# A change to a kernel

A Trainium2 kernel in raw Bass. Each change is traced through the code before it is run; then its result is given, and at the end why.

## The inputs

From the reference program:

~~~python
kernel_name = 'mk_audio_tower_d1_tok_audfeat1024_r4_acee5c'
~~~

The reference program's inputs, by name, type and shape:

~~~text
x: float32 [128, 125, 256]
L0_tok_Wv: float32 [256, 256]
L0_tok_bv: float32 [256]
L0_tok_Wo: float32 [256, 256]
L0_tok_bo: float32 [256]
L0_tok_decay_w: float32 [32]
L0_attn_log_dt: float32 [256]
L0_attn_log_A_real: float32 [256, 32]
L0_attn_A_imag: float32 [256, 32]
L0_attn_C: float32 [256, 32, 2]
L0_attn_D: float32 [256]
L0_ffn_rW1: float32 [256, 1024]
L0_ffn_rb1: float32 [1024]
L0_ffn_rW2: float32 [1024, 1024]
L0_ffn_rb2: float32 [1024]
L0_ffn_rW3: float32 [1024, 8]
L0_ffn_rb3: float32 [8]
L0_ffn_eW1: float32 [8, 256, 1024]
L0_ffn_eb1: float32 [8, 1024]
L0_ffn_eW2: float32 [8, 1024, 256]
L0_ffn_eb2: float32 [8, 256]
~~~

## The kernel

This version passes the check below. Parts that the changes do not touch are left out, as marked.

~~~python
from contextlib import ExitStack
import concourse.bass as bass
from concourse import mybir
F32 = mybir.dt.float32
F32R = mybir.dt.float32r
BF16 = mybir.dt.bfloat16
I32 = mybir.dt.int32
ALU = mybir.AluOpType
ACT = mybir.ActivationFunctionType
AX = mybir.AxisListType.X
P = 128
B, TIN, C = 128, 125, 256
# ... lines 13 to 15 left out
CC = C // P
HID = 1024
HC = HID // P
E = 8
CAP = int(T / E * 1.25)
SL = E * CAP
HSL = SL // 2
# ... lines 23 to 26 left out
PAIRS = B // 2
STEP = 4
TURNS = PAIRS // STEP
LPAD = 256
# ... lines 31 to 39 left out
def wait(eng, sem, value):
    if isinstance(value, int) and value <= 0:
        return
    eng.wait_ge(sem, value)
def wait_apart(eng, sem, value, passed):
    wait(eng, sem, value)
    if not isinstance(value, int):
        eng.sem_inc(passed, 1)
class Chain:
    def __init__(self, eng, sem, base=0):
        self.eng, self.sem, self.base, self.n = eng, sem, base, 0
# ... lines 51 to 58 left out
    pe.matmul(out, w_hi, x_hi, start=start, stop=False)
    pe.matmul(out, w_hi, x_lo, start=False, stop=False)
    return pe.matmul(out, w_lo, x_hi, start=False, stop=stop)
# ... lines 62 to 80 left out
def phase_tokens(nc, A, scratch, xn):
    h1_dram, kern_dram, taps_dram = scratch["h1"], scratch["kern"], scratch["taps"]
    with ExitStack() as ctx:
        def sb(name, shape, dt=F32):
            return ctx.enter_context(nc.sbuf_tensor(name, shape, dt))
        def sem(name):
            return ctx.enter_context(nc.semaphore(name))
# ... lines 88 to 93 left out
        conv = sb("conv", [TIN, T])
# ... lines 95 to 101 left out
        PART = 32
        sel_f32 = sb("sel_f32", [2 * PART, T])
        sel = sb("sel", [2 * PART, T], F32R)
        bias = sb("bias", [2 * PART, 2, C], F32R)
# ... lines 106 to 110 left out
        h1 = sb("h1", [T, STEP, 2, C])
        stats = sb("stats", [T, 2 * STEP, 6])
        mv = sb("mv", [T, 2 * STEP, 2])
        var = sb("var", [T, 2 * STEP])
        rstd = sb("rstd", [T, 2 * STEP])
        newton = sb("newton", [T, 2 * STEP])
        shift = sb("shift", [T, 2 * STEP])
# ... lines 118 to 160 left out
        x_loaded = [sem(f"x_loaded{k}") for k in range(STEP)]
        h1_stored = [sem(f"h1_stored{k}") for k in range(STEP)]
        conv_done = sem("conv_done")
        s_hi_ready = sem("s_hi_ready")
        s_lo_ready = sem("s_lo_ready")
        proj_done = sem("proj_done")
        h1_ready = sem("h1_ready")
        stats_done = sem("stats_done")
# ... lines 169 to 176 stand in the diff
        def load_x(sp, u, k):
            for t in (slice(0, 112), slice(112, TIN)):
                sp.dma_start(x_in[t, k], A["x"][bass.ds(2 * u, 2), t].rearrange("b t c -> t b c"))\
                  .then_inc(x_loaded[k], 16)
        block = ctx.enter_context(nc.Block())
        @block.sync
        def _(sp):
            sp.dma_start(wo[:], A["L0_tok_Wo"].rearrange("(k p) n -> p k n", p=P)).then_inc(weights_in, 16)
            sp.dma_start(wv[:], A["L0_tok_Wv"].rearrange("(k p) n -> p k n", p=P)).then_inc(weights_in, 16)
            sp.dma_start(bo_row[:], A["L0_tok_bo"].rearrange("(a n) -> a n", a=1)).then_inc(weights_in, 16)
            sp.dma_start(tap_all[:], bass.AP(A["L0_tok_decay_w"].tensor, 0, [[0, P], [1, TAPS]]))\
              .then_inc(weights_in, 16)
# ... lines 189 to 202 stand in the diff
            turn(TURNS - 1, load=False)
            turn(TURNS, load=False)
            for k in range(STEP):
                sp.wait_ge(h1_stored[k], 16 * TURNS)
            sp.wait_ge(kern_out, 16)
        @block.gpsimd
        def _(pool):
# ... lines 210 to 278 left out
            for c in range(CC):
                last = pool.tensor_tensor(kern[:, c, 127:128], kern[:, c, 127:128], d_skip[:, c:c + 1], ALU.add)
# ... lines 281 to 284 left out
        def _(act):
            act.dma_start(bv[:], A["L0_tok_bv"].rearrange("(c p) -> p c", p=P),
                          allow_slow_non_contiguous=True).then_inc(weights_in, 16)
            act.wait_ge(consts_made, 1)
            act.dma_start(tap_row[0:1, TIN - TAPS:TIN], A["L0_tok_decay_w"].rearrange("(a n) -> a n", a=1))\
# ... lines 290 to 293 left out
            act.dma_start(conv_rev[:], bass.AP(taps_dram.tensor, 0, [[1, TIN], [1, T]])).then_inc(conv_in, 16)
            act.dma_start(logs[:, 0:2], A["L0_attn_log_dt"].rearrange("(c p) -> p c", p=P),
                          allow_slow_non_contiguous=True).then_inc(modes_in, 16)
            act.dma_start(logs[:, 2:2 + CC * NM].rearrange("p (c n) -> p c n", c=CC),
                          A["L0_attn_log_A_real"].rearrange("(c p) n -> p c n", p=P)).then_inc(modes_in, 16)
            act.dma_start(a_im[:], A["L0_attn_A_imag"].rearrange("(c p) n -> p c n", p=P)).then_inc(modes_in, 16)
            act.dma_start(c_in[:], A["L0_attn_C"].rearrange("(c p) n r -> p c n r", p=P)).then_inc(modes_in, 16)
# ... lines 301 to 323 stand in the diff
            act.wait_ge(angles_ready, 1)
            act.activation(g["sin"][:], g["yi"][:], ACT.Sin).then_inc(sines_ready, 1)
            act.activation(g["cos"][:], g["t"][:], ACT.Sin).then_inc(sines_ready, 1)
            turn(1, norm=False)
            with act.Fori(2, TURNS) as i:
                turn(i)
            turn(TURNS, conv=False)
            turn(TURNS + 1, conv=False, proj=False)
        @block.vector
        def _(dve):
# ... lines 334 to 344 left out
            dve.tensor_copy(conv[:], conv_rev[:, ::-1]).then_inc(weights_ready, 1)
# ... lines 346 to 352 left out
            for j in range(2):
                low = slice(PART, 2 * PART)
                ins = dve.tensor_tensor(bias[low, j], ps_b[low, 0:C], bias[low, j].bitcast(F32), ALU.subtract)
            ins.then_inc(weights_ready, 1)
            def modes():
# ... lines 358 to 379 left out
                ch.step(dve.tensor_tensor(m["den"], m["den"], m["u"], ALU.add))
# ... lines 381 to 386 left out
                ch.step(dve.tensor_scalar(m["mag"], m["zr"], -1.0, None, ALU.add))
                ch.step(dve.tensor_tensor(m["den"], m["mag"], m["ir"], ALU.mult))
                ch.step(dve.tensor_tensor(m["t"], m["zi"], m["ii"], ALU.mult))
                ch.step(dve.tensor_tensor(m["den"], m["den"], m["t"], ALU.subtract))
                ch.step(dve.tensor_tensor(m["u"], m["mag"], m["ii"], ALU.mult))
                ch.step(dve.tensor_tensor(m["t"], m["zi"], m["ir"], ALU.mult))
                ch.step(dve.tensor_tensor(m["u"], m["u"], m["t"], ALU.add))
# ... lines 394 to 397 left out
                ch.step(dve.tensor_tensor(m["cr"], m["cr"], m["t"], ALU.subtract))
                ch.step(dve.tensor_scalar(m["cr"], m["cr"], 2.0, None, ALU.mult))
                ch.step(dve.tensor_tensor(m["ci"], m["den"], c_im, ALU.mult))
# ... lines 401 to 443 stand in the diff
            pe.wait_ge(weights_in, 80)
            for m in range(CC):
                for e in range(CC):
# ... lines 447 to 453 left out
                for m in range(CC):
                    last = pe.matmul(ps_w[d][:, 0:C], wv[:, m, d * P:(d + 1) * P], woT[:, m, :],
                                     start=(m == 0), stop=(m == CC - 1))
# ... lines 457 to 464 stand in the diff
                        for j in range(2):
                            for c in range(CC):
                                n = (j * CC + c) * T
# ... lines 468 to 474 stand in the diff
                        pe.matmul(ps_h[k][0:T, :], sel[:], bias[:].rearrange("p b c -> p (b c)"), start=True, stop=False)
                        for j in range(2):
                            for c in range(CC):
# ... lines 478 to 482 left out
            turn(0, proj=False)
            turn(1)
            with pe.Fori(2, TURNS) as i:
                turn(i)
            turn(TURNS, conv_=False)
def phase_states(nc, A, scratch, xn, raw):
    CH = 4
    UNITS = 8
    TURNS_B = C // (CH * UNITS)
    LD = 2
    SLOTS = UNITS // LD
    kern_dram, y_dram = scratch["kern"], scratch["y"]
    with ExitStack() as ctx:
        rows_in = ctx.enter_context(nc.sbuf_tensor("rows_in", [T, UNITS * CH, P], F32))
# ... lines 497 to 504 left out
        passed_dve = ctx.enter_context(nc.semaphore("b_passed_dve"))
        block = ctx.enter_context(nc.Block())
        def store_y(eng, half):
            c = slice(half * P, (half + 1) * P)
            for n in range(4):
                b = slice(n * B // 4, (n + 1) * B // 4)
                eng.dma_start(y_dram[:, b, c], xn[:, b, c]).then_inc(y_stored, 16)
        @block.sync
        def _(sp):
            def turn(i):
                for s in range(SLOTS):
                    wait(sp, toep_ready, (i - 1) * SLOTS + s + 1)
                    h = (i * UNITS + s * LD) * CH
                    rows = bass.AP(kern_dram.tensor, h * LPAD, [[1, T], [LPAD, LD * CH], [1, P]])
                    sp.dma_start(rows_in[:, s * LD * CH:(s + 1) * LD * CH, :], rows)\
                      .then_inc(toep_loaded[s], 16)
# ... lines 521 to 523 left out
            sp.dma_start(raw["w1"][:], A["L0_ffn_rW1"].rearrange("(k p) n -> p k n", p=P)).then_inc(raw_in, 16)
            sp.dma_start(raw["w2"][:], A["L0_ffn_rW2"].rearrange("(k p) n -> p k n", p=P)).then_inc(raw_in, 16)
# ... lines 526 to 530 left out
        def _(dve):
            def turn(i):
                for s in range(SLOTS):
                    dve.wait_ge(toep_loaded[s], 16 * (i + 1))
                    wait_apart(dve, y_done, (i - 1) * UNITS + (s + 1) * LD, passed_dve)
                    h = slice(s * LD * CH, (s + 1) * LD * CH)
                    dve.tensor_copy(toep[:, h, :], rows_in[:, h, T - 1::-1]).then_inc(toep_ready, 1)
# ... lines 538 to 542 left out
            def turn(i):
                for n in range(UNITS):
                    if n % LD == 0:
                        pe.wait_ge(toep_ready, i * SLOTS + n // LD + 1)
                    wait(pe, y_ready, (i - 1) * UNITS + n + 1)
                    for c in range(CH):
                        h = (i * UNITS + n) * CH + c
                        last = pe.matmul(ps[n][0:T, c, :], toep[:, n * CH + c, :], xn[:, :, bass.ds(h, 1)].rearrange("p b o -> p (b o)"),
                                         start=True, stop=True)
                    last.then_inc(y_done, 1)
# ... lines 553 to 557 left out
            def turn(i):
                for n in range(UNITS):
                    h = (i * UNITS + n) * CH
                    act.wait_ge(y_done, i * UNITS + n + 1)
                    act.copy(xn[:, :, bass.ds(h, CH)], ps[n][0:T].rearrange("p h b -> p b h")).then_inc(y_ready, 1)
# ... lines 563 to 569 left out
def phase_router(nc, A, scratch, w, raw, place, gate):
# ... lines 571 to 574 left out
    with ExitStack() as ctx:
        def sb(name, shape, dt=F32, side="left"):
            return ctx.enter_context(nc.sbuf_tensor(name, shape, dt, side=side))
        def sem(name):
            return ctx.enter_context(nc.semaphore(name))
        h1 = sb("c_h1", [T, GB, C])
# ... lines 581 to 585 left out
        stats = sb("c_stats", [T, GB, 6])
        mv = sb("c_mv", [T, GB, 2])
        var = sb("c_var", [T, GB])
        rstd = sb("c_rstd", [T, GB])
        newton = sb("c_newton", [T, GB])
        shift = sb("c_shift", [T, GB])
# ... lines 592 to 604 left out
        first = sb("first", [T, GB, E])
# ... lines 606 to 611 left out
        rows = sb("rows", [P, CC, E, GB, CAP])
# ... lines 613 to 622 left out
        stats_done = sem("c_stats_done")
        aggr_done = sem("c_aggr_done")
        prep_chain = sem("prep_chain")
        norm_ready = sem("c_norm_ready")
        norm_done = sem("c_norm_done")
# ... lines 628 to 651 left out
        passed_dve = sem("c_passed_dve")
        passed_pe = sem("c_passed_pe")
        small_in = sem("small_in")
        hi_done = sem("router_hi_done")
        w1_ready = sem("w1_ready")
        w2_ready = sem("w2_ready")
# ... lines 658 to 661 left out
        TILES = 2 * NT
        ROUTE_STEPS = 19
        PIECES = GB * CC
# ... lines 665 to 670 stand in the diff
            turn(1)
            with eng.Fori(2, NG - 1) as g:
                turn(g)
# ... lines 674 to 676 left out
        def _(sp):
            def load(g):
                wait(sp, h2_ready, g)
                sp.dma_start(h1[:], h1_dram[:, bass.ds(g * GB, GB), :]).then_inc(h1_in, 16)
                sp.dma_start(y[:], y_dram[:, bass.ds(g * GB, GB), :]).then_inc(y_in, 16)
            def store_h2(g):
                wait(sp, h2_ready, g + 1)
                sp.dma_start(h2_dram[:, bass.ds(g * GB, GB), :], h2[:]).then_inc(h2_stored, 16)
            def store_rows(g):
                wait(sp, rows_copied, PIECES * (g + 1))
                sp.dma_start(rows_dram[:, :, bass.ds(g * GB * CAP, GB * CAP)],
                             rows[:].rearrange("p c e b s -> p (c e) (b s)")).then_inc(rows_stored, 16)
            load(0)
            sp.dma_start(raw3[:], A["L0_ffn_rW3"].rearrange("(k p) n -> p k n", p=P)).then_inc(small_in, 16)
# ... lines 691 to 693 left out
            sp.dma_start(w["rb3"][:], bass.AP(A["L0_ffn_rb3"].tensor, 0, [[0, P], [1, E]])).then_inc(small_in, 16)
# ... lines 695 to 698 left out
            def turn(g):
                store_rows(g - 1)
                store_h2(g + 1)
                load(g + 2)
# ... lines 703 to 712 left out
        def _(pool):
# ... lines 714 to 719 left out
            pool.affine_select(out=w["earlier"][:], in_=w["earlier"][:], compare_op=ALU.is_gt, fill=0.0, base=0,
                               pattern=[[1, T]], channel_multiplier=-1).then_inc(consts_ready, 1)
            pool.iota(w["rank"][:], pattern=[[0, GB], [-1, E]], base=E, channel_multiplier=0,
# ... lines 723 to 728 stand in the diff
                wait(act, norm_ready, g + 1)
                wait(act, rest_ready, g)
                wait(act, xT_done, g)
                for b in range(GB):
                    act.activation(x2[:, b], h2[:, b], ACT.Identity, bias=shift[:, b:b + 1], scale=rstd[:, b:b + 1])\
                       .then_inc(norm_done, 1)
            def copy_xT(g):
                wait(act, xT_done, g + 1)
                for c in range(CC):
                    act.copy(xT_hi[:, c], ps_x[c][:, 0:GT]).then_inc(xT_hi_ready, 1)
            def relus(g, layer, tiles):
                bias = w["rb1"] if layer == 0 else w["rb2"]
                for t in tiles:
# ... lines 742 to 744 left out
                    act.activation(relu[:, t % RELU], ps_m[t % MM][:, 0:GT], ACT.Relu,
                                   bias=bias[:, t:t + 1]).then_inc(relu_done, 1)
            def copy_logT(g):
                wait(act, logT_done, g + 1)
                act.copy(logT[:], ps_l[0:2 * E, 0:GT]).then_inc(logT_copied, 1)
# ... lines 750 to 758 left out
            def part0(g):
                wait(act, rows_done, g)
                wait(act, norm_done, GB * (g + 1))
                act.copy(x2_part[0][:], x2[:]).then_inc(part0_ready, 1)
            def part1(g):
                wait(act, rest_ready, g + 1)
                act.copy(x2_part[1][:], x2_rest[:]).then_inc(part1_ready, 1)
            def turn(g, route=True, prep=True):
                relus(g, 0, range(NT))
                if route:
                    copy_logT(g - 1)
                relus(g, 1, [0])
                if route:
                    exps(g - 1)
                relus(g, 1, [1, 2, 3])
                if route:
                    copy_rows(g - 1)
                part0(g)
                relus(g, 1, [4])
                if prep:
                    norm(g + 1)
                part1(g)
                relus(g, 1, [5])
                if prep:
                    copy_xT(g + 1)
# ... lines 784 to 794 stand in the diff
                act.wait_ge(w1_ready, 1)
            def after():
                copy_logT(NG - 1)
# ... lines 798 to 801 left out
        def _(dve):
            def stats_of(g):
# ... lines 804 to 806 left out
                wait(dve, norm_done, GB * g)
                dve.tensor_tensor(h2[:], h1[:], y[:], ALU.add).then_inc(h2_ready, 1)
                wait(dve, h2_ready, g + 1)
                for b in range(GB):
                    dve.bn_stats(stats[:, b, :], h2[:, b]).then_inc(stats_done, 1)
                wait_apart(dve, stats_done, GB * (g + 1), passed_dve)
                for b in range(GB):
                    dve.bn_aggr(mv[:, b, :], stats[:, b, :]).then_inc(aggr_done, 1)
                wait(dve, aggr_done, GB * (g + 1))
                ch = Chain(dve, prep_chain, g * RSTD_STEPS)
                rstd_steps(ch, dve, mv[:, :, 1], var[:], rstd[:], newton[:])
                dve.scalar_tensor_tensor(shift[:], mv[:, :, 0], -1.0, rstd[:], ALU.mult, ALU.mult)\
                   .then_inc(norm_ready, 1)
# ... lines 820 to 835 left out
            def rest_of_x2(g):
                wait(dve, part0_ready, g + 1)
                wait(dve, part2_ready, g)
                dve.tensor_tensor(x2_rest[:], x2[:], x2_part[0][:], ALU.subtract).then_inc(rest_ready, 1)
            def part2(g):
                wait(dve, part1_ready, g + 1)
                dve.tensor_tensor(x2_part[2][:], x2_rest[:], x2_part[1][:], ALU.subtract).then_inc(part2_ready, 1)
# ... lines 843 to 850 left out
            def choose(g):
                ch = Chain(dve, route_chain, g * ROUTE_STEPS)
                wait(dve, logit_done, g + 1)
                bias = w["rb3"][0:T, :].rearrange("p (o e) -> p o e", o=1).to_broadcast((T, GB, E))
# ... lines 855 to 857 left out
                dve.tensor_tensor(logit[:], logit[:], over_e(m1), ALU.subtract).then_inc(exp_ready, 1)
# ... lines 859 to 870 left out
            def slots(g):
                at = place[:, bass.ds(g * GB * E, GB * E)]
                wait(dve, pos_done, g + 1)
                dve.tensor_scalar(key[:], chosen[:], -1000.0, 1000.0, ALU.mult, ALU.add).then_inc(route_chain, 1)
# ... lines 875 to 882 left out
            def turn(g, route=True, prep=True):
                splits(g, 0, range(NT))
                splits(g, 1, [0])
                if route:
                    choose(g - 1)
                splits(g, 1, [1])
                if prep:
                    stats_of(g + 1)
                splits(g, 1, [2])
                if route:
                    slots(g - 1)
                splits(g, 1, [3])
                rest_of_x2(g)
                splits(g, 1, [4])
                part2(g)
                splits(g, 1, [5])
                if prep:
                    split_xT(g + 1)
                splits(g, 1, [6, 7])
            def before():
                dve.wait_ge(hi_done, 1)
# ... lines 904 to 918 stand in the diff
                dve.wait_ge(consts_ready, 4)
            def after():
                choose(NG - 1)
# ... lines 922 to 924 left out
        def _(pe):
            def transpose_x2(g):
                wait(pe, norm_done, GB * (g + 1))
# ... lines 928 to 934 left out
            def layer(g, n_layer, tiles):
                w_hi, w_lo = (w["w1_hi"], w["w1_lo"]) if n_layer == 0 else (w["w2_hi"], w["w2_lo"])
                x_hi, x_lo = (xT_hi, xT_lo) if n_layer == 0 else (a1_hi, a1_lo)
                chunks = CC if n_layer == 0 else HC
# ... lines 939 to 977 left out
            def turn(g, route=True, prep=True):
                layer(g, 0, range(NT))
                if route:
                    logits(g - 1)
                else:
                    pe.wait_ge(w2_ready, HC)
                    pe.wait_ge(w3_ready, 1)
                    pe.wait_ge(consts_ready, 4)
                layer(g, 1, [0])
                if route:
                    transpose_logits(g - 1)
                layer(g, 1, [1, 2])
                if route:
                    positions(g - 1)
                layer(g, 1, [3])
                if route:
                    gather(g - 1)
                layer(g, 1, [4, 5])
                if prep:
                    transpose_x2(g + 1)
                layer(g, 1, [6, 7])
# ... lines 999 to 1008 left out
def phase_experts(nc, A, scratch, w):
    rows_dram, out_dram = scratch["rows"], scratch["slots"]
    SPT = 4
    TPE = -(-CAP // SPT)
    MM = 4
    RELU = 4
    N = SPT * B
# ... lines 1016 to 1018 left out
    with ExitStack() as ctx:
        def sb(name, shape, dt=F32):
            return ctx.enter_context(nc.sbuf_tensor(name, shape, dt))
        def sem(name):
            return ctx.enter_context(nc.semaphore(name))
        w1_raw = sb("w1_raw", [P, CC, HID])
        w2_raw = sb("w2_raw", [P, HC, C])
        w1_hi = [sb(f"d_w1_hi{n}", [P, CC, HID], F32R) for n in range(2)]
        w1_lo = [sb(f"d_w1_lo{n}", [P, CC, HID], F32R) for n in range(2)]
        w2_hi = [sb(f"d_w2_hi{n}", [P, HC, C], F32R) for n in range(2)]
        w2_lo = [sb(f"d_w2_lo{n}", [P, HC, C], F32R) for n in range(2)]
        rows = sb("d_rows", [P, CC, B * CAP])
        x_hi = [sb(f"d_x_hi{n}", [P, CC, N], F32R) for n in range(2)]
        x_lo = [sb(f"d_x_lo{n}", [P, CC, N], F32R) for n in range(2)]
# ... lines 1033 to 1036 left out
        b1_rows = sb("b1_rows", [E * HC, P])
        b1 = sb("d_b1", [P, E * HC])
        b2 = sb("d_b2", [P, 2, C])
        ps_m = [ctx.enter_context(nc.psum_tensor(f"ps_d{n}", [P, 512], F32)) for n in range(MM)]
        ps_o = [ctx.enter_context(nc.psum_tensor(f"ps_o{n}", [P, 512], F32)) for n in range(SPT)]
# ... lines 1042 to 1044 left out
        w_in = sem("d_w_in")
        b2_in = [sem(f"b2_in{n}") for n in range(2)]
        rows_in = sem("d_rows_in")
        w_hi_done = sem("w_hi_done")
        w_ready = sem("d_w_ready")
        x_hi_done = sem("x_hi_done")
        x_ready = sem("d_x_ready")
        tile_done = sem("d_tile_done")
        relu_done = sem("d_relu_done")
        hi_ready = sem("d_hi_ready")
        lo_ready = sem("d_lo_ready")
        out_done = sem("d_out_done")
# ... lines 1057 to 1062 stand in the diff
            turn(0, first=True)
# ... lines 1064 to 1069 stand in the diff
        def _(sp):
            def load_w(e):
                wait(sp, w_ready, 2 * e)
                sp.dma_start(w1_raw[:], A["L0_ffn_eW1"][bass.ds(e, 1)].rearrange("e (k p) n -> p (e k) n", p=P))\
                  .then_inc(w_in, 16)
                sp.dma_start(w2_raw[:], A["L0_ffn_eW2"][bass.ds(e, 1)].rearrange("e (k p) n -> p (e k) n", p=P))\
                  .then_inc(w_in, 16)
            def load_b2(e, q):
                sp.dma_start(b2[:, q], A["L0_ffn_eb2"][bass.ds(e, 1)].to_broadcast((P, C))).then_inc(b2_in[q], 16)
            def load_rows(e):
                wait(sp, x_ready, TPE * e)
                sp.dma_start(rows[:], rows_dram.rearrange("p (c e) n -> p c e n", c=CC)[:, :, bass.ds(e, 1), :]
                             .rearrange("p c o n -> p c (o n)")).then_inc(rows_in, 16)
            def store(e, j):
                for r in range(slots_of(j)):
# ... lines 1085 to 1093 stand in the diff
                    for j in range(TPE):
                        if j == 0:
                            wait(sp, out_ready, (e - 1) * CAP)
                            load_b2(e, q)
                            if not (last and q == 1):
                                load_w(e + 1)
                        if not (first and q == 0 and j == 0):
                            store(*before(e, j))
                        if j == 3 and not (last and q == 1):
                            load_rows(e + 1)
            in_turns(sp, turn)
            store(E - 1, TPE - 1)
            for r in range(SPT):
                sp.wait_ge(out_stored[r], 16 * E * (TPE if r < slots_of(TPE - 1) else TPE - 1))
# ... lines 1108 to 1118 stand in the diff
                n = slots_of(j)
                if j == 0:
                    wait(pool, rows_in, 16 * (e + 1))
                wait_apart(pool, tile_done, HC * (e * TPE + j - 1), passed_pool)
                s = (q * TPE + j) % 2
                for c in range(CC):
# ... lines 1125 to 1149 stand in the diff
                    for j in range(TPE):
                        e, n = 2 * i + q, slots_of(j) * B
                        for t in range(HC):
                            m = (e * TPE + j) * HC + t
                            act.wait_ge(tile_done, m + 1)
                            wait_apart(act, lo_ready, m - RELU + 1, passed_act)
                            act.activation(relu[:, t % RELU, 0:n], ps_m[t % MM][:, 0:n], ACT.Relu,
                                           bias=b1[:, bass.ds(e * HC + t, 1)]).then_inc(relu_done, 1)
            in_turns(act, turn)
        @block.vector
        def _(dve):
            def splits(e, j, q):
                n, s = slots_of(j) * B, (q * TPE + j) % 2
                for t in range(HC):
                    m = (e * TPE + j) * HC + t
# ... lines 1165 to 1167 left out
                    dve.tensor_tensor(a_lo[s][:, t, 0:n], relu[:, t % RELU, 0:n], a_hi[s][:, t, 0:n].bitcast(F32),
                                      ALU.subtract).then_inc(lo_ready, 1)
            def add_bias(e, j, q):
                if j == 0:
                    wait(dve, b2_in[q], 16 * (e // 2 + 1) if isinstance(e, int) else 8 * (e - q) + 16)
                for r in range(slots_of(j)):
                    wait(dve, out_done, e * CAP + j * SPT + r + 1)
                    wait(dve, out_stored[r], 16 * (e * (TPE if r < slots_of(TPE - 1) else TPE - 1) + j))
                    dve.tensor_tensor(out[:, r], ps_o[r][:, 0:C], b2[:, q], ALU.add).then_inc(out_ready, 1)
            def turn(i, first=False, last=False):
                for q in range(2):
                    for j in range(TPE):
                        e = 2 * i + q
# ... lines 1181 to 1186 stand in the diff
        def _(pe):
            pe.wait_ge(b1_in, 16)
            pe.transpose(ps_m[0][:, 0:E * HC], b1_rows[:], w["ident"][0:E * HC, 0:E * HC]).then_inc(b1_done, 1)
            pe.wait_ge(b1_ready, 1)
            def layer1(e, j, q):
# ... lines 1192 to 1198 stand in the diff
                    for k in range(CC):
                        o = slice(t * P, (t + 1) * P)
                        last = matmul3(pe, ps_m[t % MM][:, 0:n], w1_hi[q][:, k, o], w1_lo[q][:, k, o],
                                       x_hi[s][:, k, 0:n], x_lo[s][:, k, 0:n], k == 0, k == CC - 1)
                    last.then_inc(tile_done, 1)
# ... lines 1204 to 1209 stand in the diff
                    if j == 0 and r >= slots_of(TPE - 1):
                        past = here - slots_of(TPE - 1) - SPT
                    wait(pe, out_ready, past + 1)
                    rows_at = slice(r * B, (r + 1) * B)
                    for k in range(HC):
                        last = matmul3(pe, ps_o[r][:, 0:C], a_hi[s][:, k, rows_at], a_lo[s][:, k, rows_at],
                                       w2_hi[q][:, k], w2_lo[q][:, k], k == 0, k == HC - 1)
                    last.then_inc(out_done, 1)
            def turn(i, first=False, last=False):
                for q in range(2):
                    for j in range(TPE):
                        e = 2 * i + q
                        layer1(e, j, q)
                        if not (first and q == 0 and j == 0):
                            layer2(*before(e, j), q if j else 1 - q)
            in_turns(pe, turn)
            layer2(E - 1, TPE - 1, 1)
def phase_combine(nc, scratch, w, place, gate, result):
# ... lines 1228 to 1230 left out
    with ExitStack() as ctx:
        def sb(name, shape, dt=F32):
            return ctx.enter_context(nc.sbuf_tensor(name, shape, dt))
        def sem(name):
            return ctx.enter_context(nc.semaphore(name))
# ... lines 1236 to 1260 left out
        def _(sp):
            def load(g, k):
                for h in range(2):
                    rows = slots_dram[h * HSL:(h + 1) * HSL, bass.ds(g * GB, GB), :].rearrange("s b c -> s (b c)")
                    sp.dma_start(slots[:, k, h], rows).then_inc(slots_in[k], 16)
                sp.dma_start(h2[:, k], h2_dram[:, bass.ds(g * GB, GB), :]).then_inc(h2_in[k], 16)
            for k in range(STEP_E):
                load(k, k)
            def turn(i, load_next=True):
                for k in range(STEP_E):
                    g = i * STEP_E + k
                    wait(sp, out_ready, 2 * (g + 1))
                    sp.dma_start(result[bass.ds(g * GB, GB)].rearrange("b t c -> t b c"), out[:, k])\
                      .then_inc(out_stored[k], 16)
                    if load_next:
                        load(g + STEP_E, k)
# ... lines 1277 to 1283 left out
            def turn(i):
                for k in range(STEP_E):
                    g = i * STEP_E + k
                    span = bass.ds(g * GB * E, GB * E)
                    wait(pool, mixT_done, g - STEP_E + 1)
                    over = (T, GB * E, CAP)
                    wait(pool, hot_done, g + 1)
                    pool.tensor_tensor(mix[:, k], hot[:, k],
                                       gate[:, span].rearrange("p (n o) -> p n o", o=1).to_broadcast(over),
                                       ALU.mult).then_inc(mix_ready, 1)
# ... lines 1294 to 1298 left out
            def turn(i, mix=True, mixing=True):
                for k in range(STEP_E):
                    if mix:
                        g = i * STEP_E + k
                        wait(pe, mix_ready, g + 1)
                        wait(pe, mixT_ready, 2 * (g - 1))
                        for h in range(2):
                            for b in range(GB):
                                at = mix_at(k, b, h)
                                last = pe.transpose(ps_t[k % 2][h][0:HSL, b * T:(b + 1) * T], at, w["ident"][0:T, 0:T])
                        last.then_inc(mixT_done, 1)
                    if mixing:
                        g = (i - 1) * STEP_E + k
                        wait(pe, mixT_ready, 2 * (g + 1))
                        wait(pe, slots_in[k], 32 * i)
                        wait(pe, out_ready, 2 * (g - 1))
                        for b in range(GB):
                            for h in range(2):
                                last = pe.matmul(ps_c[k % 2][b // 2][0:T, b % 2 * C:(b % 2 + 1) * C],
                                                 mixT[:, k, h, b * T:(b + 1) * T], slots[:, k, h, b * C:(b + 1) * C],
                                                 start=(h == 0), stop=(h == 1))
                        last.then_inc(sum_done, 1)
# ... lines 1321 to 1325 left out
            def turn(i):
                for k in range(STEP_E):
                    g = i * STEP_E + k
                    wait(act, mixT_done, g + 1)
                    wait(act, sum_done, g - STEP_E + 1)
                    for h in range(2):
                        act.copy(mixT[:, k, h], ps_t[k % 2][h][0:HSL, 0:GT]).then_inc(mixT_ready, 1)
# ... lines 1333 to 1342 left out
            def turn(i, mix=True, mixing=True, ahead=True):
                for k in range(STEP_E):
                    if mix and (ahead or k + 2 < STEP_E):
                        hot_of(i * STEP_E + k + 2, (k + 2) % STEP_E)
                    if mixing:
                        g = (i - 1) * STEP_E + k
                        dve.wait_ge(sum_done, g + 1)
                        wait(dve, h2_in[k], 16 * i)
                        wait(dve, out_stored[k], 16 * (i - 1))
                        for n in range(2):
                            dve.tensor_tensor(out[:, k, 2 * n:2 * n + 2],
                                              ps_c[k % 2][n][0:T, :].rearrange("p (b c) -> p b c", b=2),
                                              h2[:, k, 2 * n:2 * n + 2], ALU.add).then_inc(out_ready, 1)
# ... lines 1356 to 1363 left out
def build(nc, A, result):
    scratch = {
        "taps": nc.dram_tensor("taps_scratch", (1, LPAD), F32).ap(),
        "kern": nc.dram_tensor("kern_scratch", (C, LPAD), F32).ap(),
        "h1": nc.dram_tensor("h1_scratch", (T, B, C), F32).ap(),
        "y": nc.dram_tensor("y_scratch", (T, B, C), F32).ap(),
        "h2": nc.dram_tensor("h2_scratch", (T, B, C), F32).ap(),
        "rows": nc.dram_tensor("rows_scratch", (P, CC * E, B * CAP), F32).ap(),
        "slots": nc.dram_tensor("slots_scratch", (SL, B, C), F32).ap(),
    }
    with ExitStack() as ctx:
        def sb(name, shape, dt=F32):
            return ctx.enter_context(nc.sbuf_tensor(name, shape, dt))
        with nc.sbuf_tensor("xn", [T, B, C], F32) as xn:
            phase_tokens(nc, A, scratch, xn)
            raw_space = ExitStack()
            raw = {n: raw_space.enter_context(nc.sbuf_tensor(f"raw_{n}", shape, F32, side="right"))
# ... lines 1381 to 1387 left out
        with ExitStack() as router:
            def rsb(name, shape, dt=F32R):
                return router.enter_context(nc.sbuf_tensor(name, shape, dt))
            w |= {"w1_hi": rsb("w1_hi", [P, CC, HID]), "w1_lo": rsb("w1_lo", [P, CC, HID]),
                  "w2_hi": rsb("w2_hi", [P, HC, HID]), "w2_lo": rsb("w2_lo", [P, HC, HID]),
                  "w3": rsb("w3", [P, HC, 2 * E]),
                  "rb1": rsb("rb1", [P, HC], F32), "rb2": rsb("rb2", [P, HC], F32), "rb3": rsb("rb3", [P, E], F32)}
# ... lines 1395 to 1414 left out
~~~

## The check

Each version is built for the chip and then run in the instruction-level simulator with its race detector on. The run must end, and the outputs must be finite and agree with the reference within bounds. A version can fail by a data race, a semaphore race, a deadlock, NaN or inf, wrong values, a read of memory that it has not written, or a refusal by the build. The simulator fills memory that was never written with NaN and refuses most reads of bytes that still belong to an earlier tile.

## Change 1, to the kernel above

~~~diff
--- before.py
+++ after.py
@@ -169,8 +169,7 @@
         aggr_done = sem("aggr_done")
         rstd_chain = sem("rstd_chain")
         norm_ready = sem("norm_ready")
-        norm0_done = sem("norm0_done")
-        norm1_done = sem("norm1_done")
+        norm_done = sem("norm_done")
         sel_made = sem("sel_made")
         passed_act = sem("a_passed_act")
         passed_dve = sem("a_passed_dve")
@@ -189,14 +188,15 @@
             for k in range(STEP):
                 load_x(sp, k, k)
             def turn(i, load=True, store=True):
-                for k in range(STEP):
-                    if store:
+                if load:
+                    for k in range(STEP):
+                        wait(sp, conv_done, i * STEP + k + 1)
+                        load_x(sp, (i + 1) * STEP + k, k)
+                if store:
+                    for k in range(STEP):
                         v = (i - 1) * STEP + k
                         wait(sp, h1_ready, v + 1)
                         sp.dma_start(h1_dram[:, bass.ds(2 * v, 2), :], h1[:, k]).then_inc(h1_stored[k], 16)
-                    if load:
-                        wait(sp, conv_done, i * STEP + k + 1)
-                        load_x(sp, (i + 1) * STEP + k, k)
             turn(0, store=False)
             with sp.Fori(1, TURNS - 1) as i:
                 turn(i)
@@ -301,23 +301,25 @@
             act.dma_start(d_skip[:], A["L0_attn_D"].rearrange("(c p) -> p c", p=P),
                           allow_slow_non_contiguous=True).then_inc(modes_in, 16)
             def turn(i, conv=True, proj=True, norm=True):
-                for k in range(STEP):
-                    if conv:
+                if conv:
+                    for k in range(STEP):
                         u = i * STEP + k
                         act.wait_ge(conv_done, u + 1)
                         wait(act, proj_done, u - STEP + 1)
                         act.activation(s_hi[:, k], ps_s[k][:, 0:2 * CC * T], ACT.Copy).then_inc(s_hi_ready, 1)
+                for k in range(STEP):
                     if norm:
                         v = (i - 2) * STEP + k
                         wait_apart(act, norm_ready, i - 1, passed_act)
-                        n = 2 * k
-                        act.activation(xn[:, bass.ds(2 * v, 1), :].rearrange("p o c -> p (o c)"), h1[:, k, 0], ACT.Identity,
-                                       bias=shift[:, n:n + 1], scale=rstd[:, n:n + 1]).then_inc(norm0_done, 1)
+                        for j in range(2):
+                            n = 2 * k + j
+                            act.activation(xn[:, bass.ds(2 * v + j, 1), :].rearrange("p o c -> p (o c)"), h1[:, k, j],
+                                           ACT.Identity, bias=shift[:, n:n + 1], scale=rstd[:, n:n + 1])\
+                               .then_inc(norm_done, 1)
                     if proj:
                         v = (i - 1) * STEP + k
                         act.wait_ge(proj_done, v + 1)
-                        wait(act, norm0_done, v - STEP + 1)
-                        wait(act, norm1_done, v - STEP + 1)
+                        wait(act, norm_done, 2 * (v - STEP + 1))
                         wait(act, h1_stored[k], 16 * (i - 1))
                         act.copy(h1[:, k], ps_h[k][0:T, :].rearrange("p (b c) -> p b c", b=2)).then_inc(h1_ready, 1)
             turn(0, proj=False, norm=False)
@@ -401,43 +403,35 @@
                 ch.step(dve.tensor_tensor(m["t"], m["u"], c_re, ALU.mult))
                 ch.step(dve.tensor_tensor(m["ci"], m["ci"], m["t"], ALU.add))
                 dve.tensor_scalar(m["ci"], m["ci"], 2.0, None, ALU.mult).then_inc(modes_ready, 1)
-            def turn(i, conv=True, proj=True, norm=True):
-                for k in range(STEP):
-                    if conv:
+            def turn(i, conv=True, proj=True):
+                if conv:
+                    for k in range(STEP):
                         u = i * STEP + k
                         dve.wait_ge(s_hi_ready, u + 1)
                         dve.tensor_tensor(s_lo[:, k], ps_s[k][:, 0:2 * CC * T], s_hi[:, k].bitcast(F32),
                                           ALU.subtract).then_inc(s_lo_ready, 1)
-                    if norm:
-                        v = (i - 2) * STEP + k
-                        wait_apart(dve, norm_ready, i - 1, passed_dve)
-                        n = 2 * k + 1
-                        dve.tensor_scalar(xn[:, bass.ds(2 * v + 1, 1), :].rearrange("p o c -> p (o c)"), h1[:, k, 1],
-                                          rstd[:, n:n + 1], shift[:, n:n + 1], ALU.mult, ALU.add).then_inc(norm1_done, 1)
-                    if proj:
+                if proj:
+                    for k in range(STEP):
                         v = (i - 1) * STEP + k
                         dve.wait_ge(h1_ready, v + 1)
                         for j in range(2):
                             dve.bn_stats(stats[:, 2 * k + j, :], h1[:, k, j]).then_inc(stats_done, 1)
-                        wait_apart(dve, stats_done, 2 * v + 2, passed_dve)
-                        for j in range(2):
-                            dve.bn_aggr(mv[:, 2 * k + j, :], stats[:, 2 * k + j, :]).then_inc(aggr_done, 1)
-                if proj:
                     v = (i - 1) * STEP
+                    wait_apart(dve, stats_done, 2 * (v + STEP), passed_dve)
+                    for n in range(2 * STEP):
+                        dve.bn_aggr(mv[:, n, :], stats[:, n, :]).then_inc(aggr_done, 1)
                     dve.wait_ge(aggr_done, 2 * (v + STEP))
-                    wait(dve, norm0_done, v)
-                    wait(dve, norm1_done, v)
+                    wait(dve, norm_done, 2 * v)
                     ch = Chain(dve, rstd_chain, (i - 1) * RSTD_STEPS)
                     rstd_steps(ch, dve, mv[:, :, 1], var[:], rstd[:], newton[:])
                     dve.scalar_tensor_tensor(shift[:], mv[:, :, 0], -1.0, rstd[:], ALU.mult, ALU.mult)\
                        .then_inc(norm_ready, 1)
-            turn(0, proj=False, norm=False)
+            turn(0, proj=False)
             modes()
-            turn(1, norm=False)
+            turn(1)
             with dve.Fori(2, TURNS) as i:
                 turn(i)
             turn(TURNS, conv=False)
-            turn(TURNS + 1, conv=False, proj=False)
         @block.tensor
         def _(pe):
             pe.wait_ge(consts_made, 3)
@@ -457,8 +451,8 @@
             last.then_inc(w_done, 1)
             pe.wait_ge(weights_ready, 2)
             def turn(i, conv_=True, proj=True):
-                for k in range(STEP):
-                    if conv_:
+                if conv_:
+                    for k in range(STEP):
                         u = i * STEP + k
                         pe.wait_ge(x_loaded[k], 32 * (i + 1))
                         wait(pe, s_lo_ready, u - STEP + 1)
@@ -468,7 +462,8 @@
                                 last = pe.matmul(ps_s[k][:, n:n + T], x_in[:, k, j, c * P:(c + 1) * P], conv[:],
                                                  start=True, stop=True)
                         last.then_inc(conv_done, 1)
-                    if proj:
+                if proj:
+                    for k in range(STEP):
                         v = (i - 1) * STEP + k
                         wait(pe, s_lo_ready, v + 1)
                         wait(pe, h1_ready, v - STEP + 1)
@@ -665,6 +660,10 @@
         def bank_of(piece):
             n = piece % 3 * SL
             return ps_x[piece // 3][:, n:n + SL]
+        def w2_low(eng, k):
+            eng.wait_ge(hi_done, k + 2)
+            eng.tensor_tensor(w["w2_lo"][:, k], raw["w2"][:, k], w["w2_hi"][:, k].bitcast(F32), ALU.subtract)\
+               .then_inc(w2_ready, 1)
         def groups(eng, turn, before, after):
             before()
             turn(0, route=False)
@@ -723,6 +722,8 @@
                       allow_small_or_imprecise_dtypes=True).then_inc(consts_ready, 1)
             pool.iota(w["slot_no"][:], pattern=[[0, GB * E], [1, CAP]], base=0, channel_multiplier=0,
                       allow_small_or_imprecise_dtypes=True).then_inc(consts_ready, 1)
+            for k in range(3):
+                w2_low(pool, k)
         @block.scalar
         def _(act):
             def norm(g):
@@ -784,11 +785,9 @@
                 relus(g, 1, [6, 7])
             def before():
                 act.copy(w["w1_hi"][:], raw["w1"][:]).then_inc(hi_done, 1)
-                for k in range(HC // 2):
+                for k in range(HC):
                     act.copy(w["w2_hi"][:, k], raw["w2"][:, k]).then_inc(hi_done, 1)
                 norm(0)
-                for k in range(HC // 2, HC):
-                    act.copy(w["w2_hi"][:, k], raw["w2"][:, k]).then_inc(hi_done, 1)
                 copy_xT(0)
                 act.wait_ge(small_in, 64)
                 act.copy(w["w3"][:, :, 0:E], raw3[:]).then_inc(hi_done, 1)
@@ -904,15 +903,11 @@
                 dve.tensor_tensor(w["w1_lo"][:], raw["w1"][:], w["w1_hi"][:].bitcast(F32), ALU.subtract)\
                    .then_inc(w1_ready, 1)
                 stats_of(0)
-                for k in range(HC // 2):
-                    dve.wait_ge(hi_done, k + 2)
-                    dve.tensor_tensor(w["w2_lo"][:, k], raw["w2"][:, k], w["w2_hi"][:, k].bitcast(F32), ALU.subtract)\
-                       .then_inc(w2_ready, 1)
+                for k in range(3, 6):
+                    w2_low(dve, k)
                 split_xT(0)
-                for k in range(HC // 2, HC):
-                    dve.wait_ge(hi_done, k + 2)
-                    dve.tensor_tensor(w["w2_lo"][:, k], raw["w2"][:, k], w["w2_hi"][:, k].bitcast(F32), ALU.subtract)\
-                       .then_inc(w2_ready, 1)
+                for k in range(6, HC):
+                    w2_low(dve, k)
                 dve.wait_ge(hi_done, HC + 2)
                 dve.tensor_tensor(w["w3"][:, :, E:2 * E], raw3[:], w["w3"][:, :, 0:E].bitcast(F32), ALU.subtract)\
                    .then_inc(w3_ready, 1)
@@ -1057,6 +1052,8 @@
         out_ready = sem("d_out_ready")
         passed_act = sem("d_passed_act")
         passed_pool = sem("d_passed_pool")
+        first_in = [sem(f"d_first_in{n}") for n in range(CC + 1)]
+        first_hi = sem("d_first_hi")
         out_stored = [sem(f"d_out_stored{n}") for n in range(SPT)]
         block = ctx.enter_context(nc.Block())
         def in_turns(eng, turn):
@@ -1064,6 +1061,8 @@
             with eng.Fori(1, E // 2 - 1) as i:
                 turn(i)
             turn(E // 2 - 1, last=True)
+        def first_tile(c):
+            return rows[:, c].rearrange("p (b s) -> p s b", s=CAP)[:, 0:SPT, :]
         def before(e, j):
             return (e, j - 1) if j else (e - 1, TPE - 1)
         @block.sync
@@ -1085,9 +1084,11 @@
                     wait(sp, out_ready, e * CAP + j * SPT + r + 1)
                     sp.dma_start(out_dram[bass.ds(e * CAP + j * SPT + r, 1)].rearrange("o b c -> b (o c)"), out[:, r])\
                       .then_inc(out_stored[r], 16)
+            for c in range(CC):
+                sp.dma_start(w1_raw[:, c], A["L0_ffn_eW1"][0, c * P:(c + 1) * P]).then_inc(first_in[c], 16)
             sp.dma_start(b1_rows[:], A["L0_ffn_eb1"].rearrange("e (k p) -> (e k) p", p=P)).then_inc(b1_in, 16)
-            load_w(0)
             load_rows(0)
+            sp.dma_start(w2_raw[:], A["L0_ffn_eW2"][0].rearrange("(k p) n -> p k n", p=P)).then_inc(first_in[CC], 16)
             def turn(i, first=False, last=False):
                 for q in range(2):
                     e = 2 * i + q
@@ -1108,11 +1109,11 @@
         @block.gpsimd
         def _(pool):
             def split_w(e, q):
-                wait(pool, w_in, 32 * (e + 1))
+                wait(pool, w_in, 32 * e)
                 wait_apart(pool, out_done, (e - 1) * CAP, passed_pool)
                 pool.tensor_copy(w1_hi[q][:], w1_raw[:]).then_inc(w_hi_done, 1)
                 pool.tensor_copy(w2_hi[q][:], w2_raw[:]).then_inc(w_hi_done, 1)
-                wait(pool, w_hi_done, 2 * (e + 1))
+                wait(pool, w_hi_done, 2 * e)
                 pool.tensor_tensor(w1_lo[q][:], w1_raw[:], w1_hi[q][:].bitcast(F32), ALU.subtract).then_inc(w_ready, 1)
                 pool.tensor_tensor(w2_lo[q][:], w2_raw[:], w2_hi[q][:].bitcast(F32), ALU.subtract).then_inc(w_ready, 1)
             def split_x(e, j, q):
@@ -1125,25 +1126,33 @@
                     src = rows[:, c].rearrange("p (b s) -> p s b", s=CAP)[:, j * SPT:j * SPT + n, :]
                     hi = x_hi[s][:, c, 0:n * B].rearrange("p (s b) -> p s b", s=n)
                     pool.tensor_copy(hi, src).then_inc(x_hi_done, 1)
-                wait(pool, x_hi_done, CC * (e * TPE + j + 1))
+                wait(pool, x_hi_done, CC * (e * TPE + j))
                 for c in range(CC):
                     src = rows[:, c].rearrange("p (b s) -> p s b", s=CAP)[:, j * SPT:j * SPT + n, :]
                     hi = x_hi[s][:, c, 0:n * B].rearrange("p (s b) -> p s b", s=n)
                     lo = x_lo[s][:, c, 0:n * B].rearrange("p (s b) -> p s b", s=n)
                     ins = pool.tensor_tensor(lo, src, hi.bitcast(F32), ALU.subtract)
                 ins.then_inc(x_ready, 1)
-            split_w(0, 0)
             def turn(i, first=False, last=False):
                 for q in range(2):
                     for j in range(TPE):
-                        split_x(2 * i + q, j, q)
+                        if not (first and q == 0 and j == 0):
+                            split_x(2 * i + q, j, q)
                         if j == 2 and not (last and q == 1):
                             split_w(2 * i + q + 1, 1 - q)
             in_turns(pool, turn)
         @block.scalar
         def _(act):
+            for c in range(CC):
+                act.wait_ge(first_in[c], 16)
+                act.copy(w1_hi[0][:, c], w1_raw[:, c]).then_inc(first_hi, 1)
             act.wait_ge(b1_done, 1)
             act.copy(b1[:], ps_m[0][:, 0:E * HC]).then_inc(b1_ready, 1)
+            act.wait_ge(rows_in, 16)
+            for c in range(CC):
+                act.copy(x_hi[0][:, c].rearrange("p (s b) -> p s b", s=SPT), first_tile(c)).then_inc(first_hi, 1)
+            act.wait_ge(first_in[CC], 16)
+            act.copy(w2_hi[0][:], w2_raw[:]).then_inc(first_hi, 1)
             act.wait_ge(b1_ready, 1)
             def turn(i, first=False, last=False):
                 for q in range(2):
@@ -1181,6 +1190,17 @@
                         splits(e, j, q)
                         if not (first and q == 0 and j == 0):
                             add_bias(*before(e, j), q if j else 1 - q)
+            for c in range(CC):
+                dve.wait_ge(first_hi, c + 1)
+                ins = dve.tensor_tensor(w1_lo[0][:, c], w1_raw[:, c], w1_hi[0][:, c].bitcast(F32), ALU.subtract)
+            ins.then_inc(w_ready, 1)
+            for c in range(CC):
+                dve.wait_ge(first_hi, CC + c + 1)
+                ins = dve.tensor_tensor(x_lo[0][:, c].rearrange("p (s b) -> p s b", s=SPT), first_tile(c),
+                                        x_hi[0][:, c].rearrange("p (s b) -> p s b", s=SPT).bitcast(F32), ALU.subtract)
+            ins.then_inc(x_ready, 1)
+            dve.wait_ge(first_hi, 2 * CC + 1)
+            dve.tensor_tensor(w2_lo[0][:], w2_raw[:], w2_hi[0][:].bitcast(F32), ALU.subtract).then_inc(w_ready, 1)
             in_turns(dve, turn)
             add_bias(E - 1, TPE - 1, 1)
         @block.tensor
@@ -1192,7 +1212,7 @@
                 n, s = slots_of(j) * B, (q * TPE + j) % 2
                 wait(pe, x_ready, e * TPE + j + 1)
                 if j == 0:
-                    wait(pe, w_ready, 2 * (e + 1))
+                    wait(pe, w_ready, 1 if isinstance(e, int) and e == 0 else 2 * (e + 1))
                 for t in range(HC):
                     m = (e * TPE + j) * HC + t
                     wait(pe, relu_done, m - MM + 1)
@@ -1204,6 +1224,8 @@
             def layer2(e, j, q):
                 s = (q * TPE + j) % 2
                 wait(pe, lo_ready, (e * TPE + j + 1) * HC)
+                if isinstance(e, int) and e == 0 and j == 0:
+                    pe.wait_ge(w_ready, 2)
                 for r in range(slots_of(j)):
                     here = e * CAP + j * SPT + r
                     past = here - SPT if j or r >= slots_of(TPE - 1) else here - slots_of(TPE - 1)
~~~

### Trace

1. Hunks in diff order.
- Tokens, semaphores: `norm0_done` and `norm1_done` become `norm_done`.
- Tokens, sync: all x loads of a turn come first, then all h1 stores.
- Tokens, scalar: the conv copies come first; norm writes both halves of `xn` with two increments.
- Tokens, vector: the norm is removed, `bn_aggr` is batched over 8 columns, and the extra last turn is dropped.
- Tokens, tensor: the conv loop precedes the proj loop; it touches `ps_s` and `ps_h`.
- Router: helper `w2_low`; pool computes k 0..2, vector computes 3..7; scalar makes all eight `w2_hi` copies before `norm(0)`.
- Experts: new semaphores `first_in[3]` and `first_hi`, and helper `first_tile`.
- Experts, sync: expert 0's `w1_raw` loads per chunk and its `w2_raw` in one DMA; `load_w(0)` is gone.
- Experts, pool: `split_w(0, 0)` and `split_x(0, 0, 0)` are gone; thresholds on `w_in`, `w_hi_done` and `x_hi_done` shift.
- Experts, scalar and vector: they split expert 0's weights and tile 0.
- Experts, tensor: `w_ready` waits 1 for layer 1 and 2 for layer 2 of expert 0.

2. Tokens, `norm_done`. Scalar turn 2, k=0: v for norm is 0 and two increments give 2. The proj part has v=4 and waits 2*(4-4+1)=2, which is exact. At k=3 it waits 8 after 8 increments. Vector turn 2 waits `norm_done` 2*4=8 before rewriting `rstd` and `shift`. In turn 1 all these values are zero or less. Turn 16 on vector waits 2*60=120, and scalar turn 16 reaches 2*4*15=120. Scalar turn 17 waits `norm_ready` 16, which vector turn 16 supplies.

3. Does removing the vector wait on `norm_ready` expose `mv`? In turn i, `bn_aggr` overwrites `mv`, which turn i-1's `shift` operation read. Vector first waits `h1_ready` v+1. Scalar makes that copy after its own `wait_apart(act, norm_ready, i - 1, ...)`. The read has therefore completed. For `stats`, the wait is 2*(v+STEP), 8 in turn 1 and 16 in turn 2, equal to the totals; `aggr_done` is waited before the next `bn_stats`.

4. Can the reordered loops form a cycle? Tensor turn i conv needs x from sync turn i-1 and `s_lo_ready` of turn i-1. Tensor proj of turn i needs `h1_ready` of scalar turn i-1. Scalar conv of turn i needs `proj_done` up to (i-1)*4+k+1, from tensor turn i. Sync turn i waits for tensor conv i before its loads and for `h1_ready` of scalar turn i before its stores, and scalar turn i needs stores of turn i-1 (16*(i-1)). Every edge goes back a turn or earlier in the same turn, so there is no cycle.

5. Router. `hi_done` is 1 after `w1_hi` and k+2 after `w2_hi[k]`; `w2_low` waits k+2. `w2_ready` gets 3 increments from pool and 5 from vector, and the printed wait is `pe.wait_ge(w2_ready, HC)`, 8, so it needs all of them. Scalar's `norm(0)` needs `stats_of(0)`, which vector reaches after `hi_done` 1. No cycle. The operands are all SBUF, which pool may access. Whether some left-out buffer overlays `raw` is not visible.

6. Experts, weights. Scalar waits `first_in[c]` and copies `w1_hi`; `first_hi` reaches 1, 2. Tile 0 takes it to 3, 4, and `w2_hi` to 5. Vector waits 1, 2, then 3, 4, then 5, which matches. `w_ready` is 1 after `w1_lo` and 2 after `w2_lo`. `load_w(1)` waits 2 before overwriting the raw buffers, so every reader has finished. It brings `w_in` to 32; `split_w(1)` waits 32*1. `w_hi_done` is then 2, matching 2*e. Pool's own `w_ready` increments follow that load, so they cannot stand in for vector's second one. This part holds.

7. Experts, tile counts. `x_hi_done` for (0,1): two copies, wait CC*(0+1)=2, exact. For (1,0): 5 tiles of pool, ten increments, wait 2*5=10, exact.

8. What wait left with the removed pool calls? `split_w(0, 0)` had `w_in`, and `split_x(0, 0, 0)` had
`if j == 0: wait(pool, rows_in, 16 * (e + 1))`. The first pool call is now `split_x(0, 1, 0)`. With j=1 the `rows_in` wait is not emitted. The next line is `wait_apart(pool, tile_done, HC * (e * TPE + j - 1), passed_pool)`; its value is 8*0=0, an int, so `wait` returns and no `sem_inc` follows. Then `pool.tensor_copy(hi, src)` reads `rows[:, c]`, slots 4..7, into `x_hi[1]`.

9. Does anything else order pool after the load of `rows`? Sync issues `load_rows(0)` inside the same block, with `.then_inc(rows_in, 16)`. Scalar waits `rows_in` 16, but pool waits on nothing scalar or vector signals before this copy. `x_hi_done` is pool's own. So the DMA write of `rows` and pool's read are unordered on every schedule. The Trainium skill's DMA page says the data is known to have landed only once the full completion increment has arrived; pool waits for none of it. Pool tiles j=2..4 do wait on `tile_done` 8 and up, hence come later, but j=1 does not.

10. A second consequence on `x_ready`. Vector increments it for tile 0 and pool for tile 1, with no order between them. The tensor engine waits `x_ready` 1 for tile 0, and pool's increment can satisfy it while `x_hi[0]` and `x_lo[0]` are unfinished. That is a semaphore race, which depends on the same missing wait. It appears after pool's two copies and two subtractions, later than the first unordered read.

11. What pool would read. `rows` lies about 80 KiB above the preceding expert buffers' base; earlier phases such as `xn` wrote in that area, so the bytes are probably stale finite data and NaN is less likely. A refusal for reading another tensor's leftover bytes is possible as the form of the report.

12. Weighing. The tokens, router and weight changes close. The certain fault is pool's read of `rows` against the sync DMA write in `split_x(0, 1, 0)`, met at the start of the expert block; the `x_ready` mix-up comes behind it. The forecast is a failure reported as a data race on `rows`, with an unwritten-data report as the main alternative.

Verdict before the run: it fails with a data race (chance of passing: 4 in 100).

### Result

The version read memory that it had not written, or went out of bounds.

~~~text
RuntimeError: Attempt to read data for sbuf tensor d_rows (id: 134) accessed memory that's potentially conflicting with
  - w3 (line 1412, 
~~~

## Trying a fix

Steps 8 and 9 found it: `d_rows` (id 134) is `rows`, read by pool in tile (0,1) before its load; the conflicting `w3` (line 1412) is an earlier owner. The message is cut after that. Repair must order both this read and step 10's `x_ready` increment.

~~~diff
--- before.py
+++ after.py
@@ -1141,4 +1141,5 @@
                         if j == 2 and not (last and q == 1):
                             split_w(2 * i + q + 1, 1 - q)
+            pool.wait_ge(x_ready, 1)
             in_turns(pool, turn)
         @block.scalar
~~~

Vector's first `x_ready` increment follows scalar's wait for `rows_in` 16 through `first_hi`, so pool now reads landed rows and can add only the second `x_ready` count. No cycle arises: scalar and vector reach that point without pool. No count or space total changes. The remaining risk is a later fault hidden by the stopped run, such as a count in a left-out line; the printed expert counts close. Chance of passing: 90 in 100.

The patched version passed the check.

The run confirms that one `pool.wait_ge(x_ready, 1)` ends the refused read of `rows`; it does not test the `x_ready` mix-up apart from that, and the patched version was not run on a chip. By the code the wait cures both. It gives up the overlap of pool's copies for tile 1 with the split of tile 0 on scalar and vector, while the splits of expert 0's weights and of tile 0 stay with those engines as the change intended.

## Why change 1 failed

The check states the deciding rule: most reads of bytes that still belong to an earlier tile are refused. Before the change, `split_x(0, 0, 0)` waited for `rows_in` first on the same queue, and its increment of `x_ready` preceded tile 1's. A chip would be harmed too (not run): the Trainium skill's DMA page says that only the full completion increment shows that the data has landed, so pool could split stale bytes.

The trace in hindsight. Steps 8 and 9 found the cause. Steps 11 and 12 weighed the report wrongly. Step 11 says "the bytes are probably stale finite data" and leaves a refusal as only "possible", and step 12 keeps an unwritten-data report, the kind that the run gave, as "the main alternative".

The check says that most reads of bytes that still belong to an earlier tile are refused, and it names no exception for finite ones. The printed queue order shows pool with no effective wait before the copy, while sync issues three other DMAs before the load of `rows`, so the read very likely comes first. Step 11 had the 80 KiB offset but did not set it against the router's printed shapes: its buffers before `w3` take 8 + 8 + 32 + 32 = 80 KiB per partition. With a common base, which is likely, that puts `w3` there.

Step 10's second fault stands by the code, though no run shows it alone. Its remark that the fault "depends on the same missing wait" is wrong: a wait on `rows_in` in pool would order the read but not pool's increment of `x_ready` after vector's. The patched version covers both, since pool waits for vector's increment before it makes its own.

Step 7's counts of 2 and 10 for `x_hi_done` hold.

To carry over. When the first call of a queue moves to another engine, list the waits that only that call made and test the next call's waits with its real numbers. List its increments too: where another engine now makes them and a wait counts only part of the total, the old queue's next increment must be ordered after them or after the wait that counts them. If it then reads a buffer ahead of its first load, compare the offset with the freed buffers: a refused read of another tile's bytes can come before any race report.
